# A change to a kernel

A Trainium2 kernel in raw Bass. Each change is traced through the code before it is run; then its result is given, and at the end why.

## The inputs

From the reference program:

~~~python
kernel_name = 'mk_adj_preln_d2_adj_r2_d24bcc'
_drawn_inputs = setup_inputs
def setup_inputs(seed: int=0):
    np.random.seed(seed)
    _w = jnp.asarray
    def _rec_inputs():
        import jax
        import jax.numpy as jnp
        _gk = jax.random.key(seed)
        x = -0.000929 + 1 * jax.random.normal(jax.random.fold_in(_gk, 1), (8192, 64), jnp.float32)
        _a = jax.random.bernoulli(jax.random.fold_in(_gk, 2), 0.000976562, (8192, 8192))
        _a = jnp.logical_or(_a, jnp.eye(8192, dtype=bool))
        _af = _a.astype(jnp.float32)
        _af = _af * jax.random.uniform(jax.random.fold_in(_gk, 3), (8192, 8192), jnp.float32, 0.05, 1)
        adj = _af
        return (x, adj)
    x, adj = _rec_inputs()
    def _L0_gnn_setup():
        import jax, jax.numpy as jnp
        import numpy as np
        P_DROP = 0.1
        key = jax.random.key(seed)
        k1, k2, k3 = jax.random.split(key, 3)
        N, D = (8192, 64)
        x = jax.random.normal(k1, (N, D), dtype=jnp.float32)
        adj = jax.random.uniform(k2, (N, N), dtype=jnp.float32)
        u = jax.random.uniform(k3, (N, D), dtype=jnp.float32)
        return {'x': x, 'adj': adj, 'u': u}
    _L0_gnn_all = _L0_gnn_setup()
    _L0_gnn_in = {k: v for k, v in _L0_gnn_all.items() if k in ('u',)}
    del _L0_gnn_all
    def _L1_gnn_setup():
        import jax, jax.numpy as jnp
        import numpy as np
        HOP = 2
        N = 8192
        HIDDEN = 64
        key = jax.random.key(seed)
        k1, k2, k3 = jax.random.split(key, 3)
        user_embs = jax.random.normal(k1, (N, HIDDEN), dtype=jnp.float32)
        adj = jax.random.uniform(k2, (N, N), dtype=jnp.float32)
        limit = float(np.sqrt(6.0 / (2 * HIDDEN + HIDDEN)))
        W = jax.random.uniform(k3, (HOP, 2 * HIDDEN, HIDDEN), dtype=jnp.float32, minval=-limit, maxval=limit)
        return {'user_embs': user_embs, 'adj': adj, 'W': W}
    _L1_gnn_all = _L1_gnn_setup()
    _L1_gnn_in = {k: v for k, v in _L1_gnn_all.items() if k in ('W',)}
    del _L1_gnn_all
    return {'x': x, 'adj': adj, 'L0_gnn_u': _L0_gnn_in['u'], 'L1_gnn_W': _L1_gnn_in['W']}
def setup_inputs(seed=0):
    import zlib
    import numpy as np
    out = dict(_drawn_inputs(seed))
    spreads = {}
    factors = {}
    for name, (base, spread) in spreads.items():
        noise = np.random.default_rng([zlib.crc32(name.encode()), seed]).standard_normal(out[name].shape)
        drawn = base * np.exp(spread * noise) if base else spread * noise
        out[name] = jnp.asarray(drawn.astype(out[name].dtype))
    for name, factor in factors.items():
        out[name] = (out[name] * factor).astype(out[name].dtype)
    return out
~~~

## The kernel

This version passes the check below. Lines that stand in the diff are not repeated here, as marked.

~~~python
from contextlib import ExitStack
import numpy as np
import concourse.bass as bass
from concourse import mybir
N, D = 8192, 64
P = 128
BLK = 512
NB = N // BLK
Q = BLK // P
# ... lines 10 to 15 stand in the diff
PT = KT // PRE
F32 = mybir.dt.float32
BF16 = mybir.dt.bfloat16
# ... lines 19 to 25 stand in the diff
        def bank(name, shape):
            return ctx.enter_context(nc.psum_tensor(name, shape, F32))
        def sem(name):
            return ctx.enter_context(nc.semaphore(name))
        ring = sb("ring", [P, SLOTS, Q * BLK])
        diag = sb("diag", [P, 2, Q * BLK])
        H = sb("H", [P, KT, 2 * D])
        X = sb("X", [P, KT, D])
# ... lines 34 to 46 stand in the diff
        wb = sb("wb", [D, 2, D])
        zeros = sb("zeros", [P, BLK], BF16)
        epsb = sb("epsb", [P, 1])
# ... lines 50 to 55 stand in the diff
        psZ = bank("psZ", [P, Q * D])
        slot_full = [sem(f"slot_full{k}") for k in range(SLOTS)]
        slot_free = [sem(f"slot_free{k}") for k in range(SLOTS)]
        diag_full, consts = sem("diag_full"), sem("consts")
        x_in = [sem(f"x_in{k}") for k in range(PRE)]
        u_in = [sem(f"u_in{k}") for k in range(PRE)]
# ... lines 62 to 79 stand in the diff
                sp.dma_start(X[:, k * PT:(k + 1) * PT, :],
                             x[:, k * PT * D:(k + 1) * PT * D]).then_inc(x_in[k], 16)
                if k >= 1:
                    sp.wait_ge(u_used, k)
                sp.dma_start(U_[:, :], u[:, k * PT * D:(k + 1) * PT * D]).then_inc(u_in[k], 16)
                if k == 0:
                    for s in range(SLOTS):
                        sp.dma_start(slot(s), adj[s]).then_inc(slot_full[s], 16)
            for s in range(SLOTS, NB):
                sp.wait_ge(slot_free[s % SLOTS], s // SLOTS)
                sp.dma_start(slot(s), adj[s]).then_inc(slot_full[s % SLOTS], 16)
            with sp.Fori(1, NB) as i:
# ... lines 92 to 115 stand in the diff
                nc.tensor.matmul(ps[:, :], zeros[:, 0:P], zeros[:, :], start=True, stop=False, skip_group_check=True)
            def one(ps, moving, h, start=False):
                for q in range(Q):
                    lo = D * (q % 2)
                    m = nc.tensor.matmul(ps[lo:lo + D, :], h(q), moving[:, q * BLK:(q + 1) * BLK],
                                         start=start and q < 2, stop=q >= Q - 2, skip_group_check=True)
                return m
            def two(ps, moving, h):
                for q in range(Q):
                    m = nc.tensor.matmul(ps[:, :], h(q), moving[:, q * BLK:(q + 1) * BLK],
                                         start=False, stop=q == Q - 1, skip_group_check=True)
                return m
            def left(j):
                return lambda q: H[:, Q * j + q, 0:D]
            def both(j):
                return lambda q: H[:, Q * j + q, :]
            def first_layer_rows():
                for q in range(Q):
                    c = slice(q * P, (q + 1) * P)
                    nc.tensor.matmul(psZ[:, q * D:(q + 1) * D], cat[:, c], eye2[:, :], start=True, stop=False)
                    m = nc.tensor.matmul(psZ[:, q * D:(q + 1) * D], fus[0:D, c], eye2[0:D, :], start=False, stop=True)
                m.then_inc(a_xp, 1)
            def transposes(src):
# ... lines 139 to 145 stand in the diff
                    m = nc.tensor.matmul(psZ[:, q * D:(q + 1) * D], hT[:, c], wb[:, hop, :], start=False, stop=True)
                return m
            pe.wait_ge(zero_ready, 1)
            pe.wait_ge(consts, 16 * 6)
            def row_a(i, first):
# ... lines 151 to 157 stand in the diff
                    if first:
                        if s % (NB // PRE) == 0:
                            pe.wait_ge(h0_ready, s // (NB // PRE) + 1)
                        pe.wait_ge(slot_full[s % SLOTS], 16 * (s // SLOTS + 1))
                        m = one(psU, slot(s), left(s))
                        m.then_inc(slot_free[s % SLOTS], 1)
                        continue
                    if s == 0:
                        first_layer_rows()
                    pe.wait_ge(slot_full[s % SLOTS], 16 * (USES * i + s // SLOTS + 1))
                    with pe.If(i < s + 1):
                        one(psU, slot(s), left(s)).then_inc(slot_free[s % SLOTS], 1)
                    with pe.Else():
                        pe.wait_ge(a_h1, s + 1)
                        two(psF, slot(s), both(s)).then_inc(slot_free[s % SLOTS], 1)
                nc.tensor.matmul(psU[:, 0:1], zeros[:, 0:P], zeros[:, 0:1], start=False, stop=True,
                                 skip_group_check=True).then_inc(a_done, 1)
            row_a(0, True)
            with pe.Fori(1, NB) as i:
                row_a(i, False)
# ... lines 178 to 240 stand in the diff
                                     ACT.Sqrt, bias=epsb[:, 0:1], scale=1.0 / D).then_inc(pre_std, 1)
# ... lines 242 to 270 stand in the diff
            def link(ins, base=0):
                count[0] += 1
                ins.then_inc(dchain, 1)
                dve.wait_ge(dchain, base + count[0])
            def norm(xin, xc, sq_, n, k0, base, var_sem, var_value, std_sem, h_out, last_sem):
                sum_, var, std, r, e, m = (st[:, j, k0:k0 + n] for j in range(6))
                wide = lambda a: a.unsqueeze(2).broadcast_to((P, n, D))
                link(nc.vector.tensor_reduce(sum_, xin, AX.X, ALU.add), base)
                link(nc.vector.tensor_scalar(m, sum_, 1.0 / D, None, ALU.mult), base)
                link(nc.vector.tensor_tensor(xc, xin, wide(m), ALU.subtract), base)
                link(nc.vector.tensor_tensor(sq_, xc, xc, ALU.mult), base)
                nc.vector.tensor_reduce(var, sq_, AX.X, ALU.add).then_inc(var_sem, 1)
                dve.wait_ge(std_sem, var_value)
                link(nc.vector.reciprocal(r, std), base)
                link(nc.vector.tensor_scalar(m, var, 1.0 / D, EPS, ALU.mult, ALU.add), base)
                link(nc.vector.tensor_tensor(e, r, r, ALU.mult), base)
                link(nc.vector.tensor_tensor(e, e, m, ALU.mult), base)
                link(nc.vector.tensor_scalar(e, e, -0.5, 1.5, ALU.mult, ALU.add), base)
                link(nc.vector.tensor_tensor(r, r, e, ALU.mult), base)
                return nc.vector.scalar_tensor_tensor(h_out, xc, 0.0, wide(r), ALU.max, ALU.mult)
            nc.vector.memset(zeros[:, :], 0.0).then_inc(zero_ready, 1)
            link(nc.vector.memset(epsb[:, :], EPS))
            link(nc.vector.memset(st[:, :, :], 0.0))
            for k in range(PRE):
                a, b = k * PT, (k + 1) * PT
                u3 = U_[:, :].rearrange("p (t d) -> p t d", d=D)
                s3 = sq[:, :].rearrange("p (t d) -> p t d", d=D)
                dve.wait_ge(x_in[k], 16)
                link(norm(X[:, a:b, :], H[:, a:b, 0:D], s3, PT, a, 0, pre_var, k + 1, pre_std, H[:, a:b, 0:D], None))
                dve.wait_ge(u_in[k], 16)
                link(nc.vector.tensor_scalar(s3, u3, float(np.float32(P_DROP)), float(np.float32(1.0) / np.float32(1.0 - P_DROP)),
                                             ALU.is_ge, ALU.mult))
                dve.sem_inc(u_used, 1)
                nc.vector.tensor_tensor(H[:, a:b, 0:D], H[:, a:b, 0:D], s3, ALU.mult).then_inc(h0_ready, 1)
            dve.wait_ge(h0_ready, PRE)
            base0 = count[0]
            per_row = 12
            with dve.Fori(0, NB) as i:
# ... lines 309 to 403 stand in the diff
    def tiles(a):
        return np.ascontiguousarray(np.asarray(a).reshape(KT, P, D).transpose(1, 0, 2)).reshape(P, KT * D)
    blocks = np.asarray(adj).reshape(NB, BLK, NB, Q, P).transpose(0, 2, 4, 3, 1)
    arrays = {
        "adj": np.ascontiguousarray(blocks).reshape(NB * NB, P, Q * BLK),
        "x": tiles(x),
        "u": tiles(L0_gnn_u),
        "w": np.ascontiguousarray(L1_gnn_W),
        "eye": np.eye(P, dtype=np.float32),
    }
# ... lines 414 to 420 stand in the diff
~~~

## The check

Each version is built for the chip and then run in the instruction-level simulator with its race detector on. The run must end, and the outputs must be finite and agree with the reference within bounds. A version can fail by a data race, a semaphore race, a deadlock, NaN or inf, wrong values, a read of memory that it has not written, or a refusal by the build. The simulator fills memory that was never written with NaN and refuses most reads of bytes that still belong to an earlier tile. The race detector takes semaphore waits and drains, with what follows from them, as order. Queue order serves between TensorE's matmuls and transposes, except in the row-tile case below; on another engine it does not order a compute instruction's write after an earlier compute instruction's read, whatever the distance. It also counts as data races, when nothing orders them, two engines on one PSUM bank and 32-partition quadrant, reads included; two matmuls from different row tiles of one tiling mode into one bank and quadrant; and two Pool instructions in which different Q7 cores both read or both write the same 16 partitions, the cores being counted from each operand's start partition. A wait on an engine's compute instruction covers its earlier compute instructions. Most reads of SBUF or PSUM bytes last written under another tensor's name are refused, padding included.

## Change 1, to the kernel above

~~~diff
--- before.py
+++ after.py
@@ -10,6 +10,8 @@
 KT = N // P
 SLOTS = 8
 USES = NB // SLOTS
+ITEMS = SLOTS // 2
+SETS = NB // ITEMS
 EPS = 1e-5
 P_DROP = 0.1
 PRE = 4
@@ -19,7 +21,12 @@
 ALU = mybir.AluOpType
 ACT = mybir.ActivationFunctionType
 AX = mybir.AxisListType
-def gnn_program(nc, adj, x, u, w, w_row, eye, out):
+def rows_in(a):
+    return ITEMS if a < SETS - 1 else ITEMS - 1
+def fours_before(a):
+    return sum(rows_in(c) * (c + 1) for c in range(a))
+ALL_FOURS = fours_before(SETS)
+def gnn_program(nc, adj, x, u, w, eye, out):
     with ExitStack() as ctx:
         def sb(name, shape, dt=F32):
             return ctx.enter_context(nc.sbuf_tensor(name, shape, dt))
@@ -34,13 +41,14 @@
         part = sb("part", [P, NB + 1, BLK])
         U_ = sb("U_", [P, PT * D])
         sq = sb("sq", [P, PT * D])
-        cat = sb("cat", [P, BLK])
-        fus = sb("fus", [P, BLK])
-        hT = sb("hT", [D, BLK])
+        cat2 = sb("cat2", [P, 2, BLK])
+        cat, fus = cat2[:, 0, :], cat2[:, 1, :]
+        hT = sb("hT", [D, 2, BLK])
         hs = sb("hs", [P, Q, D])
         h2s = sb("h2s", [P, Q, D])
         xs = sb("xs", [P, Q, D])
-        os_ = sb("os_", [P, Q, D])
+        xc = sb("xc", [P, Q, D])
+        col = sb("col", [P, Q, D])
         ident = sb("ident", [P, P])
         eye2 = sb("eye2", [P, D])
         wa = sb("wa", [P, 2, D])
@@ -50,6 +58,7 @@
         st = sb("st", [P, 8, KT])
         psU = bank("psU", [P, BLK])
         psF = bank("psF", [P, BLK])
+        psV = bank("psV", [P, BLK])
         psD1 = bank("psD1", [P, BLK])
         psD3 = bank("psD3", [P, BLK])
         psT = bank("psT", [D, BLK])
@@ -62,18 +71,38 @@
         u_used, h0_ready, pre_var, pre_std = sem("u_used"), sem("h0_ready"), sem("pre_var"), sem("pre_std")
         zero_ready = sem("zero_ready")
         dchain, settled = sem("dchain"), sem("settled")
-        a_done, a_u_out, a_f_out, a_part, a_xp = sem("a_done"), sem("a_u_out"), sem("a_f_out"), sem("a_part"), sem("a_xp")
+        a_done, a_u_out, a_f_out, a_part, a_xp = [sem(n) for n in ("a_done", "a_u_out", "a_f_out", "a_part", "a_xp")]
         a_var, a_std, a_x1, a_h1 = sem("a_var"), sem("a_std"), sem("a_x1"), sem("a_h1")
-        b_hs, b_d1, b_T, b_hT, b_cat0, b_done, b_cat, b_fout = [sem(n) for n in (
-            "b_hs", "b_d1", "b_T", "b_hT", "b_cat0", "b_done", "b_cat", "b_fout")]
+        b_hs, b_d1, b_T, b_hT, b_catlo, b_done, b_up, b_cat, b_fout = [sem(n) for n in (
+            "b_hs", "b_d1", "b_T", "b_hT", "b_catlo", "b_done", "b_up", "b_cat", "b_fout")]
         b_z, b_h2s, b_h2, b_d3, b_d3out = [sem(n) for n in ("b_z", "b_h2s", "b_h2", "b_d3", "b_d3out")]
-        c_hs, c_T, c_hT, c_done, c_cat, c_z, c_th, c_o, c_out, c_os = [sem(n) for n in (
-            "c_hs", "c_T", "c_hT", "c_done", "c_cat", "c_z", "c_th", "c_o", "c_out", "c_os")]
+        b_col, b_under, b_added = sem("b_col"), sem("b_under"), sem("b_added")
+        e_hs, e_T, e_hT, e_mm, e_cat, e_z, e_th, e_o, e_out = [sem(n) for n in (
+            "e_hs", "e_T", "e_hT", "e_mm", "e_cat", "e_z", "e_th", "e_o", "e_out")]
         block = ctx.enter_context(nc.Block())
         def settle(eng):
             eng.sem_inc(settled, 1)
         def slot(s):
             return ring[:, s % SLOTS, :]
+        def upper(eng, b, a, q, k, then, otherwise):
+            if q < a or k == 0:
+                return then()
+            with eng.If(b > k - 1):
+                then()
+            with eng.Else():
+                otherwise()
+        def under(eng, b, a, q, k, then, otherwise):
+            least = k + 2 - ITEMS * (a - q)
+            if least <= 0:
+                return then()
+            if least >= rows_in(a):
+                return otherwise()
+            with eng.If(b > least - 1):
+                then()
+            with eng.Else():
+                otherwise()
+        def fours(a, b):
+            return fours_before(a) + (a + 1) * b
         @block.sync
         def _(sp):
             for k in range(PRE):
@@ -92,24 +121,48 @@
                 for s in range(NB):
                     sp.wait_ge(slot_free[s % SLOTS], USES * i + s // SLOTS)
                     sp.dma_start(slot(s), adj[i * NB + s]).then_inc(slot_full[s % SLOTS], 16)
-            with sp.Fori(0, NB) as t:
-                for s in range(NB):
-                    with sp.If(t < s + 1):
-                        sp.wait_ge(slot_free[s % SLOTS], USES * (NB + t) + s // SLOTS)
-                        sp.sem_inc(slot_full[s % SLOTS], 16)
+            def load(k, use, block):
+                sp.wait_ge(slot_free[k], use)
+                settle(sp)
+                sp.dma_start(ring[:, k, :], block()).then_inc(slot_full[k], 16)
+            def skip(k, use):
+                sp.wait_ge(slot_free[k], use)
+                sp.sem_inc(slot_full[k], 16)
+            sp.dma_start(diag[:, 0, :], adj[NB * NB - 1]).then_inc(diag_full, 16)
+            for a in range(SETS):
+                with sp.Fori(0, rows_in(a)) as b:
+                    for q in range(a + 1):
+                        use = USES * NB + fours(a, b) + q
+                        for k in range(ITEMS):
+                            s = ITEMS * q + k
+                            upper(sp, b, a, q, k,
+                                  lambda: load(2 * k, use, lambda: adj[NB * NB - 1 - s - NB * (ITEMS * a + 1) - NB * b]),
+                                  lambda: skip(2 * k, use))
+                            under(sp, b, a, q, k,
+                                  lambda: load(2 * k + 1, use, lambda: adj[nc.s_assert_within(
+                                      NB * (NB - 1 - s) + NB - ITEMS * a - b, 0, NB * NB - 1,
+                                      skip_runtime_bounds_check_because="only rows with b > 0 get here where a is 0")]),
+                                  lambda: skip(2 * k + 1, use))
+                    sp.wait_ge(b_d3, ITEMS * a + 1 + b)
+                    settle(sp)
+                    where = NB * NB - 1 - (NB + 1) * (ITEMS * a + 1) - (NB + 1) * b
+                    with sp.If(b % 2 == 0):
+                        sp.dma_start(diag[:, 1, :], adj[where]).then_inc(diag_full, 16)
                     with sp.Else():
-                        sp.wait_ge(slot_free[s % SLOTS], USES * (NB + t) + s // SLOTS)
-                        settle(sp)
-                        sp.dma_start(slot(s), adj[NB * NB - 1 - s - t * NB]).then_inc(slot_full[s % SLOTS], 16)
-            with sp.Fori(0, NB) as t:
-                for s in range(NB):
-                    with sp.If(t < NB - 1 - s):
-                        sp.wait_ge(slot_free[s % SLOTS], USES * (2 * NB + t) + s // SLOTS)
-                        settle(sp)
-                        sp.dma_start(slot(s), adj[(NB - 1) * NB + s - t * NB]).then_inc(slot_full[s % SLOTS], 16)
-                    with sp.Else():
-                        sp.wait_ge(slot_free[s % SLOTS], USES * (2 * NB + t) + s // SLOTS)
-                        sp.sem_inc(slot_full[s % SLOTS], 16)
+                        sp.dma_start(diag[:, 0, :], adj[where]).then_inc(diag_full, 16)
+            def load_tail(r, j, use, row):
+                load((2 * r + j) % SLOTS, use, lambda: adj[NB * row + 1 - j])
+            base = USES * NB + ALL_FOURS
+            for j in range(2):
+                load_tail(0, j, base, NB - 1)
+            with sp.Fori(0, 3) as c:
+                for k in range(ITEMS):
+                    for j in range(2):
+                        load_tail(1 + k, j, base + (1 + k) // ITEMS + c, NB - 2 - k - ITEMS * c)
+            for j in range(2):
+                load_tail(13, j, base + 3, 2)
+            sp.wait_ge(slot_free[4], base + 3)
+            sp.dma_start(ring[:, 4, :], adj[NB]).then_inc(slot_full[4], 16)
         @block.tensor
         def _(pe):
             def open_bank(ps):
@@ -139,7 +192,7 @@
                 for q in range(Q):
                     m = nc.tensor.transpose(psT[:, q * P:(q + 1) * P], src[:, q, :], ident[:, :])
                 return m
-            def weights(hop):
+            def weights(hop, cat=cat, hT=hT[:, 0, :]):
                 for q in range(Q):
                     c = slice(q * P, (q + 1) * P)
                     nc.tensor.matmul(psZ[:, q * D:(q + 1) * D], cat[:, c], wa[:, hop, :], start=True, stop=False)
@@ -151,7 +204,6 @@
                 if not first:
                     pe.wait_ge(a_u_out, i)
                     pe.wait_ge(a_f_out, i)
-                    pe.wait_ge(a_part, i)
                 open_bank(psU)
                 open_bank(psF)
                 for s in range(NB):
@@ -178,63 +230,123 @@
             pe.wait_ge(a_u_out, NB)
             pe.wait_ge(a_f_out, NB)
             first_layer_rows()
-            pe.sem_inc(b_T, 1)
-            pe.wait_ge(diag_full, 32)
-            pe.wait_ge(a_part, NB)
-            with pe.Fori(0, NB) as t:
+            fixed = lambda h: lambda q: h[:, q, :]
+            def row_b(t, a=None, b=None):
                 pe.wait_ge(b_fout, t + 1)
                 open_bank(psF)
                 pe.wait_ge(b_hs, t + 1)
-                pe.wait_ge(diag_full, 16 * (t + 1))
-                pe.wait_ge(b_cat0, t + 1)
-                with pe.If(t % 2 == 0):
-                    one(psD1, diag[:, 0, :], lambda q: hs[:, q, :], start=True).then_inc(b_d1, 1)
-                with pe.Else():
-                    one(psD1, diag[:, 1, :], lambda q: hs[:, q, :], start=True).then_inc(b_d1, 1)
+                settle(pe)
                 transposes(hs).then_inc(b_T, 1)
-                for s in range(NB):
-                    pe.wait_ge(slot_full[s % SLOTS], 16 * (USES * (NB + t) + s // SLOTS + 1))
-                    with pe.If(t < s + 1):
-                        pe.sem_inc(slot_free[s % SLOTS], 1)
-                    with pe.Else():
-                        pe.wait_ge(b_h2, s + 2)
-                        two(psF, slot(s), both(NB - 1 - s)).then_inc(slot_free[s % SLOTS], 1)
+                for q in range(0 if a is None else a + 1):
+                    use = USES * NB + fours(a, b) + q
+                    for k in range(ITEMS):
+                        s = ITEMS * q + k
+                        item = ITEMS * (fours(a, b) + q) + k
+                        def pass_slot(m):
+                            pe.wait_ge(slot_full[m], 16 * use + 16)
+                            pe.sem_inc(slot_free[m], 1)
+                        def right():
+                            pe.wait_ge(slot_full[2 * k], 16 * use + 16)
+                            pe.wait_ge(b_h2, s + 2)
+                            two(psF, ring[:, 2 * k, :], both(NB - 1 - s)).then_inc(slot_free[2 * k], 1)
+                        def below():
+                            if k == 0:
+                                pe.wait_ge(b_col, t)
+                            pe.wait_ge(slot_full[2 * k + 1], 16 * use + 16)
+                            pe.wait_ge(b_added, item + 1)
+                            m = one((psU, psV)[k % 2], ring[:, 2 * k + 1, :], fixed(col), start=True)
+                            m.then_inc(slot_free[2 * k + 1], 1)
+                            nc.tensor.matmul((psU, psV)[k % 2][:, 0:1], zeros[:, 0:P], zeros[:, 0:1], start=False, stop=True,
+                                             skip_group_check=True).then_inc(b_under, 1)
+                        def none_below():
+                            pe.wait_ge(b_added, item + 2)
+                            pe.sem_inc(b_under, 1)
+                            pass_slot(2 * k + 1)
+                        upper(pe, b, a, q, k, right, lambda: pass_slot(2 * k))
+                        under(pe, b, a, q, k, below, none_below)
                 nc.tensor.matmul(psF[:, 0:1], zeros[:, 0:P], zeros[:, 0:1], start=False, stop=True,
                                  skip_group_check=True).then_inc(b_done, 1)
-                with pe.If(t < 1):
+                pe.wait_ge(diag_full, 16 * t + 16)
+                if a is None:
+                    one(psD1, diag[:, 0, :], fixed(hs), start=True).then_inc(b_d1, 1)
                     pe.sem_inc(b_d3, 1)
-                with pe.Else():
-                    pe.wait_ge(b_d3out, t)
-                    with pe.If(t % 2 == 1):
-                        one(psD3, diag[:, 0, :], lambda q: h2s[:, q, :], start=True).then_inc(b_d3, 1)
-                    with pe.Else():
-                        one(psD3, diag[:, 1, :], lambda q: h2s[:, q, :], start=True).then_inc(b_d3, 1)
+                else:
+                    for last, (ps, h, there) in enumerate(((psD1, hs, b_d1), (psD3, h2s, b_d3))):
+                        if last:
+                            pe.wait_ge(b_d3out, t)
+                            pe.wait_ge(b_h2, t + 1)
+                        with pe.If(b % 2 == 0):
+                            one(ps, diag[:, 1 - last, :], fixed(h), start=True).then_inc(there, 1)
+                        with pe.Else():
+                            one(ps, diag[:, last, :], fixed(h), start=True).then_inc(there, 1)
                 pe.wait_ge(b_cat, t + 1)
+                pe.wait_ge(b_catlo, t + 1)
                 pe.wait_ge(b_hT, t + 1)
                 weights(0).then_inc(b_z, 1)
+            row_b(0)
+            for a in range(SETS):
+                with pe.Fori(0, rows_in(a)) as b:
+                    row_b(b + ITEMS * a + 1, a, b)
+            base = USES * NB + ALL_FOURS
+            def row_tail(r, k, use):
+                ps = (psU, psV)[k % 2]
+                for j in range(2):
+                    m = (2 * k + j) % SLOTS
+                    pe.wait_ge(slot_full[m], 16 * use + 16)
+                    if j == 0:
+                        pe.wait_ge(e_cat, r + 1)
+                    else:
+                        pe.wait_ge(b_h2, NB + 1)
+                    for q in range(Q):
+                        lo = D * (q % 2)
+                        x = nc.tensor.matmul(ps[lo:lo + D, :], left(1 - j)(q), ring[:, m, q * BLK:(q + 1) * BLK],
+                                             start=j == 0 and q < 2, stop=j == 1 and q >= 2, skip_group_check=True)
+                    x.then_inc(slot_free[m], 1)
+                nc.tensor.matmul(ps[:, 0:1], zeros[:, 0:P], zeros[:, 0:1], start=False, stop=True,
+                                 skip_group_check=True).then_inc(e_mm, 1)
+            def turn_tail(r):
+                pe.wait_ge(e_hT, r + 1)
+                pe.wait_ge(e_hs, r + 1)
+                settle(pe)
+                transposes(hs).then_inc(e_T, 1)
+            def out_tail(r, k):
+                pe.wait_ge(e_cat, r + 3)
+                pe.wait_ge(e_hT, r + 2)
+                pe.wait_ge(e_th, r + 1)
+                settle(pe)
+                weights(1, cat2[:, k % 2, :], hT[:, k % 2, :]).then_inc(e_z, 1)
+            pe.sem_inc(e_T, 1)
+            row_tail(0, 0, base)
+            turn_tail(0)
             pe.wait_ge(b_d3out, NB)
-            pe.wait_ge(b_h2, NB + 1)
-            one(psD3, diag[:, (NB - 1) % 2, :], lambda q: h2s[:, q, :], start=True).then_inc(b_d3, 1)
-            with pe.Fori(0, NB) as t:
-                pe.wait_ge(c_cat, t + 1)
-                open_bank(psU)
-                for s in range(NB):
-                    pe.wait_ge(slot_full[s % SLOTS], 16 * (USES * (2 * NB + t) + s // SLOTS + 1))
-                    with pe.If(t < NB - 1 - s):
-                        pe.wait_ge(b_h2, NB + 1 - s)
-                        one(psU, slot(s), left(s)).then_inc(slot_free[s % SLOTS], 1)
-                    with pe.Else():
-                        pe.sem_inc(slot_free[s % SLOTS], 1)
-                nc.tensor.matmul(psU[:, 0:1], zeros[:, 0:P], zeros[:, 0:1], start=False, stop=True,
-                                 skip_group_check=True).then_inc(c_done, 1)
-                pe.wait_ge(c_hs, t + 1)
-                settle(pe)
-                transposes(hs).then_inc(c_T, 1)
-                pe.wait_ge(c_cat, t + 2)
-                pe.wait_ge(c_hT, t + 1)
-                weights(1).then_inc(c_z, 1)
+            one(psD3, diag[:, (NB - 1) % 2, :], fixed(h2s), start=True).then_inc(b_d3, 1)
+            with pe.Fori(0, 3) as c:
+                for k in range(1, 1 + ITEMS):
+                    r = ITEMS * c + k
+                    row_tail(r, k, c + base + k // ITEMS)
+                    turn_tail(r)
+                    out_tail(r - 1, k - 1)
+            row_tail(13, 1, base + 3)
+            turn_tail(13)
+            out_tail(12, 0)
+            pe.wait_ge(slot_full[4], 16 * (base + 4))
+            pe.wait_ge(e_cat, 14 + 1)
+            one(psU, ring[:, 4, :], left(0), start=True).then_inc(slot_free[4], 1)
+            nc.tensor.matmul(psU[:, 0:1], zeros[:, 0:P], zeros[:, 0:1], start=False, stop=True,
+                             skip_group_check=True).then_inc(e_mm, 1)
+            turn_tail(14)
+            out_tail(13, 1)
+            turn_tail(15)
+            out_tail(14, 0)
+            out_tail(15, 1)
         @block.scalar
         def _(act):
+            act.dma_start(ident[:, :], eye).then_inc(consts, 16)
+            act.dma_start(eye2[0:D, :], eye[0:D, 0:D]).then_inc(consts, 16)
+            act.dma_start(eye2[D:P, :], eye[0:D, 0:D]).then_inc(consts, 16)
+            act.dma_start(wa[0:D, :, :], w[:, 0:D, :].rearrange("k r c -> r k c")).then_inc(consts, 16)
+            act.dma_start(wa[D:P, :, :], w[:, 0:D, :].rearrange("k r c -> r k c")).then_inc(consts, 16)
+            act.dma_start(wb[:, :, :], w[:, D:2 * D, :].rearrange("k r c -> r k c")).then_inc(consts, 16)
             for k in range(PRE):
                 act.wait_ge(pre_var, k + 1)
                 nc.scalar.activation(st[:, 2, k * PT:(k + 1) * PT], st[:, 1, k * PT:(k + 1) * PT],
@@ -242,29 +354,41 @@
             with act.Fori(0, NB) as i:
                 act.wait_ge(a_done, i + 1)
                 nc.scalar.activation(cat[:, :], psU[:, :], ACT.Copy).then_inc(a_u_out, 1)
-                nc.scalar.activation(fus[0:D, :], psF[0:D, :], ACT.Copy).then_inc(a_f_out, 1)
                 act.wait_ge(a_var, i + 1)
                 nc.scalar.activation(st[:, 2, 0:Q], st[:, 1, 0:Q], ACT.Sqrt, bias=epsb[:, 0:1],
                                      scale=1.0 / D).then_inc(a_std, 1)
             act.wait_ge(a_xp, NB)
-            act.sem_inc(b_cat0, 1)
-            with act.Fori(0, NB) as t:
-                act.wait_ge(b_T, t + 2)
-                nc.scalar.activation(hT[:, :], psT[:, :], ACT.Copy).then_inc(b_hT, 1)
+            def row_b(t):
+                act.wait_ge(b_T, t + 1)
+                nc.scalar.activation(hT[:, 0, :], psT[:, :], ACT.Copy).then_inc(b_hT, 1)
                 act.wait_ge(b_d1, t + 1)
-                nc.scalar.activation(cat[:, :], psD1[:, :], ACT.Copy).then_inc(b_cat0, 1)
-                act.wait_ge(b_z, t + 1)
+                nc.scalar.activation(cat[0:D, :], psD1[0:D, :], ACT.Copy).then_inc(b_catlo, 1)
                 act.wait_ge(b_h2, t + 1)
                 act.wait_ge(b_d3, t + 1)
+                act.wait_ge(b_z, t + 1)
                 nc.scalar.activation(h2s[:, :, :], psZ[:, :].rearrange("p (q d) -> p q d", d=D),
                                      ACT.Tanh).then_inc(b_h2s, 1)
             with act.Fori(0, NB) as t:
-                act.wait_ge(c_T, t + 1)
-                nc.scalar.activation(hT[:, :], psT[:, :], ACT.Copy).then_inc(c_hT, 1)
-                act.wait_ge(c_z, t + 1)
-                act.wait_ge(c_o, t + 1)
+                row_b(t)
+            def turn_tail(r, k):
+                act.wait_ge(e_T, r + 2)
+                nc.scalar.activation(hT[:, k % 2, :], psT[:, :], ACT.Copy).then_inc(e_hT, 1)
+            def out_tail(r):
+                act.wait_ge(e_o, r + 1)
+                act.wait_ge(e_z, r + 1)
                 nc.scalar.activation(xs[:, :, :], psZ[:, :].rearrange("p (q d) -> p q d", d=D),
-                                     ACT.Tanh).then_inc(c_th, 1)
+                                     ACT.Tanh).then_inc(e_th, 1)
+            act.sem_inc(e_hT, 1)
+            act.sem_inc(e_th, 1)
+            turn_tail(0, 0)
+            with act.Fori(0, 7) as c:
+                for k in range(1, 3):
+                    r = 2 * c + k
+                    turn_tail(r, k)
+                    out_tail(r - 1)
+            turn_tail(15, 1)
+            out_tail(14)
+            out_tail(15)
         @block.vector
         def _(dve):
             count = [0]
@@ -309,95 +433,137 @@
                 count[0] = 0
                 base = base0 + per_row * i
                 dve.wait_ge(a_done, i + 1)
-                nc.vector.tensor_copy(part[D:P, bass.ds(i, 1), :], psF[D:P, :].unsqueeze(1)).then_inc(a_part, 1)
+                dve.wait_ge(a_part, i + 1)
+                nc.vector.tensor_copy(fus, psF[:, :]).then_inc(a_f_out, 1)
                 dve.wait_ge(a_xp, i + 1)
                 rows = X[:, bass.ds(Q * i, Q), :]
                 link(nc.vector.tensor_tensor(xs[:, :, :], psZ[:, :].rearrange("p (q d) -> p q d", d=D), rows, ALU.add), base)
-                link(norm(xs[:, :, :], os_[:, :, :], h2s[:, :, :], Q, 0, base, a_var, i + 1, a_std,
+                link(norm(xs[:, :, :], xc[:, :, :], h2s[:, :, :], Q, 0, base, a_var, i + 1, a_std,
                           H[:, bass.ds(Q * i, Q), D:2 * D], None), base)
                 settle(dve)
                 nc.vector.tensor_copy(rows, xs[:, :, :]).then_inc(a_h1, 1)
                 assert count[0] == per_row
             base0 += per_row * NB
             dve.wait_ge(a_h1, NB)
+            dve.wait_ge(a_part, NB + 1)
             dve.sem_inc(b_fout, 1)
             dve.sem_inc(b_h2, 1)
-            per_row = 2
-            with dve.Fori(0, NB) as t:
-                count[0] = 0
-                base = base0 + per_row * t
+            dve.sem_inc(b_added, 2)
+            high = cat[D:P, :].unsqueeze(1)
+            def end_row_b(t, first=False):
                 own = bass.ds(NB - 1 - t, 1)
-                up = cat[D:P, :].unsqueeze(1)
-                dve.wait_ge(b_cat0, t + 2)
+                dve.wait_ge(b_done, t + 1)
                 settle(dve)
-                link(nc.vector.tensor_tensor(up, up, part[D:P, own, :], ALU.add), base)
-                dve.wait_ge(b_done, t + 1)
-                nc.vector.tensor_tensor(up, psF[D:P, :].unsqueeze(1), up, ALU.add).then_inc(b_cat, 1)
-                link(nc.vector.tensor_copy(part[0:D, own, :], psF[0:D, :].unsqueeze(1)), base)
-                dve.sem_inc(b_fout, 1)
-                with dve.If(t < 1):
+                nc.vector.tensor_tensor(high, psF[D:P, :].unsqueeze(1), part[D:P, own, :], ALU.add).then_inc(b_up, 1)
+                nc.vector.tensor_copy(part[0:D, own, :], psF[0:D, :].unsqueeze(1)).then_inc(b_fout, 1)
+                dve.wait_ge(b_up, t + 1)
+                dve.wait_ge(b_d1, t + 1)
+                nc.vector.tensor_tensor(high, psD1[D:P, :].unsqueeze(1), high, ALU.add).then_inc(b_cat, 1)
+                if first:
                     dve.sem_inc(b_d3out, 1)
-                with dve.Else():
+                else:
                     dve.wait_ge(b_d3, t + 1)
+                    dve.wait_ge(b_fout, t + 1)
                     settle(dve)
-                    below = bass.ds(NB - t, 1)
-                    lo = part[0:D, below, :]
+                    before = bass.ds(NB - t, 1)
+                    lo = part[0:D, before, :]
                     nc.vector.tensor_tensor(lo, psD3[0:D, :].unsqueeze(1), lo, ALU.add)
-                    nc.vector.tensor_copy(part[D:P, below, :], psD3[D:P, :].unsqueeze(1)).then_inc(b_d3out, 1)
+                    nc.vector.tensor_copy(part[D:P, before, :], psD3[D:P, :].unsqueeze(1)).then_inc(b_d3out, 1)
                 dve.wait_ge(b_h2s, t + 1)
+                settle(dve)
                 nc.vector.tensor_copy(H[:, bass.ds(Q * (NB - 1) - Q * t, Q), 0:D], h2s[:, :, :]).then_inc(b_h2, 1)
-                assert count[0] == per_row
+            end_row_b(0, True)
+            for a in range(SETS):
+                with dve.Fori(0, rows_in(a)) as b:
+                    for q in range(a + 1):
+                        for k in range(ITEMS):
+                            s = ITEMS * q + k
+                            item = ITEMS * (fours(a, b) + q) + k
+                            def add():
+                                dve.wait_ge(b_under, item + 1)
+                                dve.wait_ge(b_added, item + 1)
+                                nc.vector.tensor_tensor(part[:, NB - 1 - s, :], (psU, psV)[k % 2][:, :],
+                                                        part[:, NB - 1 - s, :], ALU.add).then_inc(b_added, 1)
+                            def no_add():
+                                dve.wait_ge(b_under, item + 1)
+                                dve.sem_inc(b_added, 1)
+                            under(dve, b, a, q, k, add, no_add)
+                    end_row_b(b + ITEMS * a + 1)
+            dve.sem_inc(e_cat, 2)
+            dve.sem_inc(e_o, 1)
+            dve.wait_ge(b_added, 2 + ITEMS * ALL_FOURS)
+            def sum_tail(r, k):
+                dve.wait_ge(e_mm, r + 1)
+                settle(dve)
+                nc.vector.tensor_tensor(cat2[:, k % 2, :].unsqueeze(1), (psU, psV)[k % 2][:, :].unsqueeze(1),
+                                        part[:, bass.ds(NB - 1 - r, 1), :], ALU.add).then_inc(e_cat, 1)
+            def out_tail(r):
+                dve.wait_ge(e_th, r + 2)
+                settle(dve)
+                rows = X[:, bass.ds(Q * (NB - 1) - Q * r, Q), :]
+                nc.vector.tensor_tensor(rows, xs[:, :, :], rows, ALU.add).then_inc(e_o, 1)
+            sum_tail(0, 0)
             dve.wait_ge(b_d3, NB + 1)
-            link(nc.vector.tensor_tensor(part[0:D, 0, :], psD3[0:D, :], part[0:D, 0, :], ALU.add), base0 + per_row * NB - per_row)
-            link(nc.vector.tensor_copy(part[D:P, 0, :], psD3[D:P, :]), base0 + per_row * NB - per_row)
-            dve.sem_inc(b_d3out, 1)
-            dve.sem_inc(c_cat, 1)
-            dve.sem_inc(c_o, 1)
-            with dve.Fori(0, NB) as t:
-                own = bass.ds(NB - 1 - t, 1)
-                dve.wait_ge(c_done, t + 1)
-                settle(dve)
-                nc.vector.tensor_tensor(cat[:, :].unsqueeze(1), psU[:, :].unsqueeze(1), part[:, own, :], ALU.add).then_inc(c_cat, 1)
-                dve.wait_ge(c_th, t + 1)
-                dve.wait_ge(c_os, t + 1)
-                nc.vector.tensor_tensor(os_[:, :, :], xs[:, :, :], X[:, bass.ds(Q * (NB - 1) - Q * t, Q), :],
-                                        ALU.add).then_inc(c_o, 1)
+            nc.vector.tensor_tensor(part[0:D, 0, :], psD3[0:D, :], part[0:D, 0, :], ALU.add)
+            nc.vector.tensor_copy(part[D:P, 0, :], psD3[D:P, :]).then_inc(b_d3out, 1)
+            with dve.Fori(0, 7) as c:
+                for k in range(1, 3):
+                    r = 2 * c + k
+                    sum_tail(r, k)
+                    out_tail(r - 1)
+            dve.wait_ge(b_d3out, NB + 1)
+            dve.wait_ge(e_z, 14)
+            nc.vector.tensor_copy(cat2[:, 1, :], part[:, 0, :]).then_inc(e_cat, 1)
+            out_tail(14)
+            out_tail(15)
         @block.gpsimd
         def _(pool):
-            pool.dma_start(ident[:, :], eye).then_inc(consts, 16)
-            pool.dma_start(eye2[0:D, :], eye[0:D, 0:D]).then_inc(consts, 16)
-            pool.dma_start(eye2[D:P, :], eye[0:D, 0:D]).then_inc(consts, 16)
-            pool.dma_start(wa[0:D, :, :], w[:, 0:D, :].rearrange("k r c -> r k c")).then_inc(consts, 16)
-            pool.dma_start(wa[D:P, :, :], w[:, 0:D, :].rearrange("k r c -> r k c")).then_inc(consts, 16)
-            pool.dma_start(wb[:, :, :], w[:, D:2 * D, :].rearrange("k r c -> r k c")).then_inc(consts, 16)
-            for t in range(2):
-                pool.dma_start(diag[:, t, :], adj[(NB - 1 - t) * (NB + 1)]).then_inc(diag_full, 16)
+            pool.sem_inc(a_part, 1)
+            with pool.Fori(0, NB) as i:
+                pool.wait_ge(a_f_out, i + 1)
+                settle(pool)
+                nc.gpsimd.tensor_copy(part[D:P, bass.ds(i, 1), :], fus[D:P, :].unsqueeze(1)).then_inc(a_part, 1)
+            pool.wait_ge(a_part, NB + 1)
             pool.wait_ge(a_h1, NB)
-            own = lambda t, lo: H[:, bass.ds(Q * (NB - 1) - Q * t, Q), lo:lo + D]
-            nc.gpsimd.tensor_copy(hs[:, :, :], own(0, D)).then_inc(b_hs, 1)
-            pool.wait_ge(b_T, 2)
-            nc.gpsimd.tensor_copy(hs[:, :, :], own(1, D)).then_inc(b_hs, 1)
-            with pool.Fori(1, NB - 1) as t:
-                pool.wait_ge(b_T, t + 2)
+            nc.gpsimd.tensor_copy(hs[:, :, :], H[:, Q * (NB - 1):, D:2 * D]).then_inc(b_hs, 1)
+            def h2_of_column(a, b):
+                first = nc.s_assert_within(Q * (NB - ITEMS * a) - Q * b, 0, Q * (NB - 1),
+                                           skip_runtime_bounds_check_because="only rows with b > 1 get here where a is 0")
+                pool.wait_ge(b_under, ITEMS * fours(a, b))
+                pool.wait_ge(b_h2, b + ITEMS * a + 1)
                 settle(pool)
-                nc.gpsimd.tensor_copy(hs[:, :, :], own(t + 1, D)).then_inc(b_hs, 1)
-                pool.wait_ge(b_d3, t + 1)
+                nc.gpsimd.tensor_copy(col[:, :, :], H[:, bass.ds(first, Q), 0:D]).then_inc(b_col, 1)
+            for a in range(SETS):
+                with pool.Fori(0, rows_in(a)) as b:
+                    t = b + ITEMS * a + 1
+                    pool.wait_ge(b_d1, t)
+                    settle(pool)
+                    nc.gpsimd.tensor_copy(hs[:, :, :], H[:, bass.ds(Q * (NB - 1) - Q * t, Q), D:2 * D]).then_inc(b_hs, 1)
+                    if a:
+                        h2_of_column(a, b)
+                    else:
+                        with pool.If(b > 1):
+                            h2_of_column(a, b)
+                        with pool.Else():
+                            pool.sem_inc(b_col, 1)
+            def h2_of(r):
+                nc.gpsimd.tensor_copy(hs[:, :, :], H[:, bass.ds(Q * (NB - 1) - Q * r, Q), 0:D]).then_inc(e_hs, 1)
+            def store(r):
+                pool.wait_ge(e_o, r + 2)
                 settle(pool)
-                with pool.If(t % 2 == 1):
-                    pool.dma_start(diag[:, 0, :], adj[(NB - 2) * (NB + 1) - (NB + 1) * t]).then_inc(diag_full, 16)
-                with pool.Else():
-                    pool.dma_start(diag[:, 1, :], adj[(NB - 2) * (NB + 1) - (NB + 1) * t]).then_inc(diag_full, 16)
-            pool.wait_ge(b_T, NB + 1)
-            pool.sem_inc(c_os, 1)
+                pool.dma_start(out[NB - 1 - r], X[:, bass.ds(Q * (NB - 1) - Q * r, Q), :]
+                               .rearrange("p q d -> p (q d)")).then_inc(e_out, 16)
+            pool.wait_ge(b_d1, NB)
+            nc.gpsimd.tensor_copy(hs[:, :, :], H[:, Q * (NB - 1):, 0:D]).then_inc(e_hs, 1)
             pool.wait_ge(b_h2, NB + 1)
-            with pool.Fori(0, NB) as t:
-                nc.gpsimd.tensor_copy(hs[:, :, :], H[:, bass.ds(Q * (NB - 1) - Q * t, Q), 0:D]).then_inc(c_hs, 1)
-                pool.wait_ge(c_o, t + 2)
+            with pool.Fori(1, NB) as r:
+                pool.wait_ge(e_T, r + 1)
                 settle(pool)
-                pool.dma_start(out[NB - 1 - t], os_[:, :, :].rearrange("p q d -> p (q d)")).then_inc(c_out, 16)
-                pool.wait_ge(c_out, 16 * (t + 1))
-                pool.sem_inc(c_os, 1)
-            pool.wait_ge(c_out, 16 * NB)
+                h2_of(r)
+                store(r - 1)
+            pool.wait_ge(e_o, NB + 1)
+            pool.dma_start(out[0], X[:, 0:Q, :].rearrange("p q d -> p (q d)")).then_inc(e_out, 16)
+            pool.wait_ge(e_out, 16 * NB)
 def kernel(x, adj, L0_gnn_u, L1_gnn_W):
     import concourse.bacc as bacc
     from concourse.bass_utils import run_bass_kernel_spmd
@@ -414,7 +580,7 @@
     nc = bacc.Bacc("TRN2", target_bir_lowering=False, num_devices=1)
     ins = {k: nc.dram_tensor(f"{k}_dram", a.shape, F32, kind="ExternalInput").ap() for k, a in arrays.items()}
     out = nc.dram_tensor("out_dram", (NB, P, Q * D), F32, kind="ExternalOutput").ap()
-    gnn_program(nc, ins["adj"], ins["x"], ins["u"], ins["w"], None, ins["eye"], out)
+    gnn_program(nc, ins["adj"], ins["x"], ins["u"], ins["w"], ins["eye"], out)
     r = run_bass_kernel_spmd(nc, [{f"{k}_dram": a for k, a in arrays.items()}], core_ids=[0])
     got = r.results[0]["out_dram"]
     return np.asarray(got).reshape(NB, P, Q, D).transpose(0, 2, 1, 3).reshape(N, D)
~~~

### Trace

1. Hunks in order.
- Constants: `ITEMS`=4, `SETS`=4; `rows_in` gives 4,4,4,3; `fours_before` gives 0,4,12,24; `ALL_FOURS`=36.
- SBUF: `cat`, `fus` become halves of `cat2`; `hT` doubles; `xc`, `col` replace `os_`. PSUM: new bank `psV`.
- New semaphores `b_catlo`, `b_up`, `b_col`, `b_under`, `b_added`, `e_*`; helpers `upper`, `under`.
- SP: phases B and C merged; `diag` loads moved here from Pool; tail loads.
- PE: `a_part` waits removed; new `row_b` and tail.
- ACT: constant loads moved here; `fus` copy removed; `cat[0:D]` only in phase B.
- DVE: `fus` copy from `psF`; `end_row_b`; `part` adds; tail writes into `X`.
- Pool: `part[D:P]` copy, `hs` and `col` copies, stores from `X`.

2. Space and operands. PSUM holds seven banks of eight. The new DVE adds that read PSUM take one PSUM input and one SBUF input. Pool touches SBUF only.

3. Phase A. The DVE copy into `fus` waits `a_part >= i+1`, which covers Pool's read of row i-1. It waits `a_done >= i+1`, which follows `first_layer_rows` of row i-1 in PE order. PE reopens `psF` after `a_f_out >= i`, now raised by DVE, the only reader. Pool reads after `a_f_out >= i+1`. Closed. `part[0:D, i]` is first written by `end_row_b` at t=15-i; the add for s<t needs rows already ended, which the DVE waits cover below.

4. Ring counts. After phase A each slot has 32 uses. Phase B adds 36, so `base`=68. Tail: r=0 uses slots 0,1 at 68. For c=0, rows 1..3 use slots 2..7 at 68 and row 4 uses slots 0,1 at 69. After c=2, slots 2..7 stand at 71 and slots 0,1 at 72. Row 13 takes slots 2,3 at 71; slot 4 at 71 gives `16 * (base + 4)`=16·72. SP and PE agree.

5. Coverage. With t=4a+1+b, `upper` runs for s<t: at q=a, k≤b means s≤t-1. `under` runs for s≤t-3 with column 17-t: row 15-s ≥ 18-t lies strictly below the diagonal. Columns 14..2 are covered for t=3..15, and columns 1, 0 in the tail. `col` first=4·(17-t), the h2 of trip t-2; Pool waits `b_h2 >= t`, reached at the end of trip t-2. Consistent.

6. `diag`. Is `diag_full` met by two DMAs in flight? SP loads the block for t=0 into buffer 0 with no wait. For t=1 it waits `b_d3 >= 1`. That increment is `pe.sem_inc(b_d3, 1)` after `pe.wait_ge(diag_full, 16)`, so the second increment follows the wait. For t=2, buffer 0 is overwritten after `b_d3 >= 2`, raised by the psD3 matmul of t=1, the last reader of buffer 0. For t=1, buffer 1 has no earlier reader. The final psD3 reads buffer 1, loaded at t=15 (b=2, even). Closed.

7. `hs` in phase B. Pool rewrites it after `b_d1 >= t`, raised by the psD1 matmul of trip t-1, which now follows `transposes(hs)`. Both readers are covered. `psT` rewrite in t+1: PE waited `b_hT >= t+1`. `psD1` rewrite: PE waited `b_cat` and `b_catlo`. ACT reads quadrants 0–1 of `psD1` and DVE quadrants 2–3, which are different.

8. `cat` halves. DVE writes `cat[D:P]` at t after `b_done >= t+1`, later in PE order than `weights(0)` of t-1. At t=0 it follows the last `first_layer_rows`. ACT's write follows `b_d1 >= t+1`. `psZ` rewrite at t: PE waited `b_h2 >= t+1`, behind DVE's `b_h2s >= t`. At t=0, `b_fout >= 1` follows `a_h1 >= NB`. Closed.

9. DVE against itself in `end_row_b`. The add on `lo = part[0:D, NB-t]` reads the copy of trip t-1, whose `b_fout` increment gave value t+1; `dve.wait_ge(b_fout, t + 1)` covers it. The copy into `part[D:P, before]` overwrites bytes read at t-1, covered by `b_up >= t`. The first add of trip t touches `part[15-s]`, s≤t-3, last written at trip s+1≤t-2 under `b_d3out`. It waits `b_under`, behind PE's `b_d3out >= t-1` in trip t-1, which covers trip t-2. Closed.

10. `b_added` and `b_under`. `b_added` is 2 plus the items done. `below` for item n waits n+1, so item n-2 is done, the same bank parity. Can a sequencer increment overtake an engine one? `none_below` waits n+2: item n-1 is done, so DVE saw `b_under >= n`, and the matmul increment has landed. On DVE, `no_add` waits `b_under >= n+1`, which PE raised after seeing `b_added >= n+2`. `add` waits `b_added >= n+1` itself. Where `add` at n follows `add` at n-1, the targets differ. The same target recurs at least four items later. Ordered.

11. `col`. Pool waits `b_under >= 4·fours(a,b)`, all earlier items. `below` waits `b_col >= t` at k=0; q=0, k=0 is active for every t≥3. The two sequencer increments precede the first copy (t=1,2). No cycle: Pool needs only trip t-1 work.

12. Tail start. `row_tail(0)` waits `e_cat >= 1`, which is `dve.sem_inc(e_cat, 2)` issued after the loop. Does it cover the last read of `psU`? The DVE had waited `b_h2s >= 16`, behind `b_z`. In trip 15, s=13,14,15 are `none_below`, whose wait n+2 covers the add at s=12. Closed. `sum_tail(0)` writes `cat` after `e_mm`, behind `weights(0)` of t=15. j=0 reads column 1's h2 from t=14, covered by PE's `b_h2 >= 16`.

13. Tail loop. `sum_tail(r)` overwrites the half read by `out_tail(r-2)`, issued before `row_tail(r)`. ACT `turn_tail(r)` waits `e_T >= r+2`; its `hT` half was read by `out_tail(r-2)`, issued before `turn_tail(r)` for r≤14. For r=15 the order is `out_tail(13,1)`, `turn_tail(15)`, so it is covered. `turn_tail(0)` writes `hT[:,0]` after the t=15 weights. `out_tail(0)` rewrites `psZ` after `b_h2 >= 17`. `xs`: ACT waits `e_o >= r+1`. Pool's `hs` waits `e_T >= r+1`. The final `cat2[:,1]` copy waits `e_z >= 14` and `b_d3out >= 17`; `e_cat` reaches 2+15+1=18 for `out_tail(15)`. Cycle check: `store(r-1)` needs PE `out_tail(r-1)`, which follows `turn_tail(r)`, which needs from Pool only `h2_of(r)`, issued before the store. PE's `b_d3out >= 16` is met by DVE's loop.

14. Sequencer increments in the tail. `act.sem_inc(e_hT, 1)` releases `turn_tail(0)`, which also waits `e_hs >= 1`; the earlier `psT` read was covered by `b_hT >= 16`. That `hs` copy reads row 15's h2 from t=0, which Pool saw through `b_h2`. `pe.sem_inc(e_T, 1)` precedes the transposes, and waiters use values 2 and above.

15. Weighing. No unordered pair, cycle or index error emerged. The riskiest access is the alternating `psU`/`psV` write against the DVE add, closed by `pe.wait_ge(b_added, item + 1)`. Remaining risk lies in the unsummed SBUF total, the builder's handling of the new dynamic indices, and the detector's view of the mixed increments. The forecast is a pass.

Verdict before the run: it passes the check (chance of passing: 62 in 100).

### Result

The version passed the check.

## Why change 1 passed

A near version failed with a semaphore race:

~~~text
SemaphoreRace: PE (I-2215) increments semaphore 114:slot_free6 from 37 to 38 and is not ordered after SP (I-573)'s wait for it >= 37, which can be met by PE (I-2091) (incremented it to 37) and also by this update: on hardware the wait may pass after either.
~~~

From that version to this one:

~~~diff
--- before.py
+++ after.py
@@ -243,4 +243,7 @@
                         s = ITEMS * q + k
                         item = ITEMS * (fours(a, b) + q) + k
+                        def pass_slot(m):
+                            pe.wait_ge(slot_full[m], 16 * use + 16)
+                            pe.sem_inc(slot_free[m], 1)
                         def right():
                             pe.wait_ge(slot_full[2 * k], 16 * use + 16)
@@ -259,6 +262,6 @@
                             pe.wait_ge(b_added, item + 2)
                             pe.sem_inc(b_under, 1)
-                            pe.sem_inc(slot_free[2 * k + 1], 1)
-                        upper(pe, b, a, q, k, right, lambda: pe.sem_inc(slot_free[2 * k], 1))
+                            pass_slot(2 * k + 1)
+                        upper(pe, b, a, q, k, right, lambda: pass_slot(2 * k))
                         under(pe, b, a, q, k, below, none_below)
                 nc.tensor.matmul(psF[:, 0:1], zeros[:, 0:P], zeros[:, 0:1], start=False, stop=True,
~~~

The weakest place was the skipped ring slots in the merged phase B. For such a slot SP runs `skip`: `sp.wait_ge(slot_free[k], use)`, then `sp.sem_inc(slot_full[k], 16)`. PE must free the slot without a matmul.

The near version freed it with a bare `pe.sem_inc(slot_free[2 * k], 1)`. The message names `slot_free6` going from 37 to 38 against SP's wait for >= 37. Slot 6 is `2 * k` with k=3. With use = 32 + fours(a, b) + q, use 37 is a=1, b=0, q=1 (32+4+1). There `q < a` is false and `b > k - 1` is false, so the slot is skipped. Nothing made PE wait for SP, and nothing ordered the bare sequencer increment after the matmul whose completion raised the count to 37, so SP's wait could be met by either increment.

The rule behind the message: an increment past a waited value must be ordered after that wait, or after the increments that the wait counted. `pass_slot` supplies the order with `pe.wait_ge(slot_full[m], 16 * use + 16)`, here 608, which SP reaches only after its wait for 37. The passing kernel also freed skipped slots by `pe.sem_inc`, but a `slot_full` wait stood above its `pe.If`, covering both branches. The near version moved that wait into `right` and `below`, so its skip paths lost that order. The pass is a simulator result; the chip is not run.

The trace in hindsight. The forecast was right. It passed over the closest risk: step 4 recounts ring uses (base 68), but no step tests the skipped slot's `slot_free` increment against SP's wait, which `pass_slot` closes. Steps 10 and 15 decided it, on the `b_added`/`b_under` chain.

Step 5 holds when recounted: at q=a, `b > k - 1` means k≤b, so s≤t-1, and columns 14..2 are covered. Step 2's growth of 2 KiB (`hT`) plus 1 KiB (`col`) holds, as `xc` replaces `os_`. One clause of step 9 is false: for s≤t-4, `part[15-s]` was last written by the add of trip t-1, not at trip s+1. Step 10 still orders that pair: the same target recurs at least four items later, and `add` waits `b_added >= item + 1`, which covers every item up to item-2.

Step 2 did not form the SBUF total. The result settles space, the dynamic indices and the mixed increments for the simulator.

To carry over. When a change moves a ring's `slot_full` wait from above a branch into the branches that read data, check that each skip path still waits on `slot_full` before its sequencer increment of `slot_free`; otherwise that increment is unordered with the producer's wait, and it races unless it is ordered after the increments that the wait counted.
